# A change to a kernel

A Trainium2 kernel in raw Bass. Each change is traced through the code before it is run; then its result is given, and at the end why.

## The inputs

The reference program's inputs, by name, type and shape:

~~~text
x: float32 [1024, 512]
src: int32 [16384]
dst: int32 [16384]
L0_gnn_Wq: float32 [512, 512]
L0_gnn_bq: float32 [512]
L0_gnn_Wk: float32 [512, 512]
L0_gnn_bk: float32 [512]
L0_gnn_Wv: float32 [512, 512]
L0_gnn_bv: float32 [512]
L0_mix_W_in: float32 [512, 512]
L0_mix_b_in: float32 [512]
L0_mix_W_q: float32 [64, 4]
L0_mix_W_k: float32 [64, 4]
L0_mix_W_v: float32 [64, 64]
L0_mix_W_out: float32 [512, 512]
L0_mix_b_out: float32 [512]
L0_ffn_weight: float32 [512, 512]
L0_ffn_bias: float32 [512]
L1_gnn_Wq: float32 [2, 512, 512]
L1_gnn_bq: float32 [2, 512]
L1_gnn_Wk: float32 [2, 512, 512]
L1_gnn_Wv: float32 [2, 512, 512]
L1_gnn_Wo: float32 [2, 512, 512]
L1_gnn_bo: float32 [2, 512]
L1_gnn_W1: float32 [2, 256, 512]
L1_gnn_b1: float32 [2, 256]
L1_gnn_W2: float32 [2, 512, 256]
L1_gnn_b2: float32 [2, 512]
L1_gnn_g1: float32 [2, 512]
L1_gnn_beta1: float32 [2, 512]
L1_gnn_g2: float32 [2, 512]
L1_gnn_beta2: float32 [2, 512]
L1_gnn_ln_g: float32 [512]
L1_gnn_ln_b: float32 [512]
L1_mix_Wqkv: float32 [512, 1536]
L1_mix_Wout: float32 [512, 512]
L1_mix_bout: float32 [512]
L1_ffn_and_w1: float32 [160, 160]
L1_ffn_and_b1: float32 [160]
L1_ffn_and_w2: float32 [160, 160]
L1_ffn_and_b2: float32 [160]
L1_ffn_or_w1: float32 [160, 160]
L1_ffn_or_b1: float32 [160]
L1_ffn_or_w2: float32 [160, 160]
L1_ffn_or_b2: float32 [160]
L1_ffn_xor_w1: float32 [160, 160]
L1_ffn_xor_b1: float32 [160]
L1_ffn_xor_w2: float32 [160, 160]
L1_ffn_xor_b2: float32 [160]
~~~

## The kernel

This version passes the check below. Parts that the changes do not touch are left out, as marked.

~~~python
import numpy as np
import concourse.bass as bass
from concourse import mybir
from contextlib import ExitStack
N = 1024
D = 512
E = 16384
P = 128
TT = N // P
FC = D // P
EC = E // P
H = 8
DH = D // H
R = 4
L = 2
# ... lines 16 to 19 left out
EPS = 1e-5
NO_EDGE = -1e30
NEG = -1e6
MAGIC = 1.5 * 2.0 ** 23
GC = 2
NG = EC // GC
SHIFT = NG
RING = 8
UNITS = H * TT
LAG = 4
LAG0 = 2
# ... lines 31 to 54 left out
BETWEEN = [
    [("kxT", 0), ("v0", 0), ("xmT", 0), ("v0", 1)],
    [("kvT", 0), ("v0", 2), ("mixM", 0), ("v0", 3)],
    [("mixout", 0), ("mixout", 1), ("q0", 0)],
    [("mixout", 2), ("mixout", 3), ("q0", 1)],
    [("q0", 2)],
    [("q0", 3)],
# ... lines 62 to 67 stand in the diff
        for i in range(count):
            jobs.append(((name, i), engines[i % len(engines)]))
    A, V = "act", "dve"
    add("bounds", 1, [V])
    on_act = ("b0", "kq", "uc", "ekt", "kx", "qsT", "kxT", "kvT", "mixM")
    for job in BEFORE_COUNTS:
        jobs.append((job, A if job[0] in on_act else V))
    for t in range(TT):
        jobs.append((("counts", t), A))
        for job in BETWEEN[t]:
            jobs.append((job, A if job[0] in on_act else V))
    add("adjT", TT, [V, A])
    for n in range(TT + LAG0 + 1):
        if n == 7:
            add("wsum", 1, [V])
        if n < TT:
            jobs.append((("score0", n), V))
        if 0 <= n - LAG0 < TT:
# ... lines 86 to 96 stand in the diff
    add("den", 1, [V])
    jobs.extend([(("gv0", 0), V), (("gv0", 1), A)])
    add("zb", 4, [V])
    jobs.extend([(("gv0", 2), V), (("gv0", 3), A)])
    add("mixout1", 4, [V])
    for l in range(L):
        if l:
            add(f"gv{l}", 4, [V, A])
        for step, i in attention_order():
            engine = {"q": V, "k": V, "score": V, "turn": (V, A)[i % 2], "rsum": V, "rsum_bc": V, "agg": A}[step]
            jobs.append(((f"{step}{l}g", i), engine))
        add(f"wo{l}", FC, [V])
        add(f"h{l}", 2, [A])
        add(f"f{l}", FC, [V])
    add("gT", 4, [V])
    add("fT", 2, [V, A])
    add("hid", 2 * HG, [V, A])
    add("y", 2, [V, A])
    add("yT", 2, [V])
    return jobs
# ... lines 117 to 123 stand in the diff
COLS = {}
def _col(name, n):
    COLS[name] = (sum(w for _, w in COLS.values()), n)
for _n in ("bq", "bk", "b_in"):
    _col(_n, FC)
for _l in range(L):
# ... lines 130 to 136 left out
WSLOTS = 3
WEIGHTS = [("winT", 2), ("wqT", 0), ("wkT", 1), ("win", 0), ("wout", 1), ("ffn", 0)]
# ... lines 139 to 141 left out
WSLOT = dict(WEIGHTS)
# ... lines 143 to 147 left out
def build(nc, a, out):
# ... lines 149 to 153 left out
    with ctx:
        def sb(name, shape, dt=fp32):
            return ctx.enter_context(nc.sbuf_tensor(name, shape, dt))
        def sem(name):
            return ctx.enter_context(nc.semaphore(name))
        X = sb("X", [P, TT, D])
        xn_at = nc.sbuf_base
        XN = sb("XN", [P, TT, D])
# ... lines 162 to 174 left out
        PT = sb("PT", [P, 12288])
        KS = [KS0, nc.alloc_sbuf_tensor_at("KS1", [P, 2, N], fp32r, offset=pt_at + 4 * 10240)]
        sm_at = nc.sbuf_base
        SM = sb("SM", [P, 2, N])
# ... lines 179 to 188 left out
        mv = sb("mv", [P, TT, 2])
        rstd = sb("rstd", [P, TT])
# ... lines 191 to 193 left out
        tiny = sb("tiny", [P, 4])
# ... lines 195 to 224 left out
        def part(n, rows=P):
# ... lines 226 to 238 left out
        ek = part(256).rearrange("p (t n) -> p t n", t=TT)
        kxT = part(128).rearrange("p (c n) -> p c n", c=FC)
        xmT = part(128).rearrange("p (c n) -> p c n", c=FC)
        hm = part(128).rearrange("p (c n) -> p c n", c=FC)
        kvT = part(128).rearrange("p (c n) -> p c n", c=FC)
        kqT, kx = qz[0:97, 0:N], qz[0:32, N:N + D]
        mixM = QF[0:34, :]
        qsT = BC[:].rearrange("p a b -> p (a b)")[0:34, :]
# ... lines 247 to 252 stand in the diff
        KS1 = PT[:, 8704:8736].rearrange("p (c h) -> p c h", c=FC)
        selh = PT[:, 11392:11904].rearrange("p (c n) -> p c n", c=FC)
        blk = PT[:, 11264:11392]
        hm1 = PT[:, 11904:12032].rearrange("p (c n) -> p c n", c=FC)
        XTR, XTL = split_at("XTR", ag_at, [P, FC, N]), split_at("XTL", qs_at, [P, FC, N])
        WL = [split_at(f"WL{s}", w_at + 4 * FC * D * s, [P, FC, D]) for s in range(WSLOTS)]
        WKR = split_at("WKR", ks_at, [P, FC, D])
        ROUNDED = {"k1": WKR, "v1": WL[0], "q1": WKR, "gv0": WKR}
# ... lines 261 to 282 left out
        flags = ag[:, 576:608].rearrange("p (t j) -> p t j", t=TT)
        ysel = ag[:, 608:656].rearrange("p (t r k) -> p t r k", t=TT, r=2)
        pick = ag[:, 656:680].rearrange("p (t k) -> p t k", t=TT)
        res = ag[:, 688:704].rearrange("p (t r) -> p t r", t=TT)
        act_on = ag[:, 704:712]
# ... lines 288 to 294 stand in the diff
        idx_loaded, cols_loaded, bd_loaded, nib_loaded = (
            sem(n) for n in ("idx_loaded", "cols_loaded", "bd_loaded", "nib_loaded"))
        const_made, bd_cleared, blk_made, i16_made = (
            sem(n) for n in ("const_made", "bd_cleared", "blk_made", "i16_made"))
        pool_link, dve_link = sem("pool_link"), sem("dve_link")
        bounds_made, onehot_ready, onehot_used, mm_bounds = (
            sem(n) for n in ("bounds_made", "onehot_ready", "onehot_used", "minmax_made"))
        sums_made, bnd_made = sem("prefix_sums_made"), sem("bnd_made")
        v_loaded, mixrows_loaded, ones_row_made, x_var, x_std, x_shift_made = (
            sem(n) for n in ("v_loaded", "mixrows_loaded", "ones_row_made", "x_var", "x_std", "x_shift_made"))
        wq_rounded, m_rounded, m0_split, wv_rounded, wv_split, x0_rounded, keys_normed = (
            sem(n) for n in ("wq_rounded", "m_rounded", "m0_split", "wv_rounded", "wv_split", "x0_rounded", "keys_normed"))
        counts_floored, logs_taken, mask_made = sem("counts_floored"), sem("logs_taken"), sem("mask_made")
        negm_made, masked0, probs0 = sem("negm_made"), sem("masked0"), sem("probs0")
# ... lines 309 to 314 stand in the diff
            sem(n) for n in ("probs", "recips", "bn_ready", "state_ready", "act_chunk_ready"))
        q_rounded, q_split, k_rounded, sel_made = (sem(n) for n in ("q_rounded", "q_split", "k_rounded", "sel_made"))
        v0_rounded, q0_rounded, p0_rounded = (sem(n) for n in ("v0_rounded", "q0_rounded", "p0_rounded"))
        xT_rounded, w_rounded, w_split, x_whole, ffn_made, ffn_added, z_cleared = (
            sem(n) for n in ("xT_rounded", "w_rounded", "w_split", "x_whole", "ffn_made", "ffn_added", "z_cleared"))
        m1_rounded, q1_scaled_rounded, q1_scaled_split = (
            sem(n) for n in ("m1_rounded", "q1_scaled_rounded", "q1_scaled_split"))
        hid_ready, stored = sem("features_ready"), sem("stored")
        shift_added, out_summed, nibbles_added, hid_cleared, w1_split, sum_ready = (
            sem(n) for n in ("shift_added", "out_summed", "nibbles_added", "hid_cleared", "w1_split", "sum_coefficients_ready"))
# ... lines 325 to 331 stand in the diff
        def done(eng, name, i):
            eng.wait_ge(*evacuated(name, i))
        def col(name, c=None):
            at, w = COLS[name]
            return cols[:, at:at + w] if c is None else cols[:, at + c:at + c + 1]
        def wtile(name):
            return W[:, WSLOT[name], :].rearrange("p (k n) -> p k n", k=FC)
        def w_ready(eng, name):
            eng.wait_ge(w_loaded[WSLOT[name]], 16 * W_ROUND[name])
# ... lines 341 to 345 left out
        def turned(eng, copy_out, l, n):
            g = n // 4
            if g >= 2:
                eng.wait_ge(psum_full, INDEX[(f"agg{l}g", g - 2)] + 1)
            else:
                eng.wait_ge(psum_full, INDEX[("mixout1", 3) if l == 0 else ("agg0g", UNITS // 4 - 1)] + 1)
# ... lines 352 to 362 left out
        def _(sp):
# ... lines 364 to 367 left out
            def load_weight(name):
                s = WSLOT[name]
                if W_BEFORE[name]:
                    sp.wait_ge(psum_full, INDEX[LAST_USE[W_BEFORE[name]]] + 1)
# ... lines 372 to 408 left out
        def _(pool):
            links = [0]
            def link(ins):
                links[0] += 1
                ins.then_inc(pool_link, 1)
                pool.wait_ge(pool_link, links[0])
# ... lines 415 to 444 left out
            for i in range(TT + 2):
# ... lines 446 to 449 left out
                if i < TT:
                    done(pool, "adjT", 6)
                    done(pool, "adjT", 7)
                    if i >= 2:
                        pool.wait_ge(masked0, i - 1)
                        pool.wait_ge(mask_made, i - 1)
# ... lines 456 to 462 stand in the diff
            def rest_of_weight(n):
                name = SPLIT_WEIGHTS[n]
                pool.wait_ge(w_rounded, n + 1)
# ... lines 466 to 472 stand in the diff
            link(nc.gpsimd.memset(blk[DH:P, DH:P], 1.0))
            link(head_mask(hm1))
            link(nc.gpsimd.memset(selh, 0.0))
            s4 = selh.rearrange("k c (e m) -> k c e m", e=2)
# ... lines 477 to 479 left out
            for j in range(4):
                done(pool, "xT2", j)
                js = slice(2 * j * P, 2 * (j + 1) * P)
# ... lines 483 to 486 left out
            for t in range(TT):
                nc.gpsimd.tensor_tensor(X[:, t, :], X[:, t, :], row("L1_mix_bout"), ALU.add).then_inc(x1_biased, 1)
# ... lines 489 to 500 left out
            for l in range(L):
                for j in range(H):
                    done(pool, f"q{l}g", j)
                    if j >= 2:
                        pool.wait_ge(psum_full, INDEX[(f"score{l}g", 8 * j - 9)] + 1)
                    pool.wait_ge(q_rounded, H * l + j + 1)
                    nc.gpsimd.tensor_tensor(QS[:, j % 2, 1, :], QF[:], QS[:, j % 2, 0, :].bitcast(fp32),
                                            ALU.subtract).then_inc(q_split, 1)
            pool.wait_ge(psum_full, INDEX[(f"turn{L - 1}g", UNITS - 1)] + 1)
# ... lines 510 to 515 left out
            for t in range(TT):
                nc.gpsimd.tensor_tensor(X[:, t, :], X[:, t, :], row("L1_gnn_ln_b"), ALU.add).then_inc(shift_added, 1)
            pool.wait_ge(shift_added, TT)
            pool.wait_ge(psum_full, INDEX[(f"wo{L - 1}", 3)] + 1)
# ... lines 520 to 524 left out
            link(nc.gpsimd.tensor_scalar(W1r[:], W1s, 1.0, None, ALU.mult))
            nc.gpsimd.tensor_tensor(W1r[64:P, :], W1s[64:P, :], W1r[64:P, :].bitcast(fp32), ALU.subtract).then_inc(w1_split, 1)
        @block.scalar
        def _(act):
            def copy_out(dst, name, i, view=None):
                src = full(act, name, i)
                src = src if view is None else view(src)
                nc.scalar.activation(dst, src, ACT.Copy).then_inc(act_evacuated, 1)
# ... lines 533 to 544 stand in the diff
                nc.scalar.activation(ROUNDED[name][:], wtile(name), ACT.Copy).then_inc(w_rounded, 1)
            act.wait_ge(bd_cleared, 1)
            for at, name in ((0, "mk"), (64, "mq")):
                for e in range(2):
                    dst = bd_flat[e * DH:(e + 1) * DH, at + R * e:at + R * e + 4 * 104].rearrange("p (c x) -> p c x", x=104)[:, :, 0:R]
                    act.dma_start(dst, a[name].unsqueeze(1).broadcast_to([DH, FC, R])).then_inc(bd_loaded, 16)
            for e in range(2):
                act.dma_start(bdv[e * DH:(e + 1) * DH, e * DH:(e + 1) * DH], a["mv"]).then_inc(bd_loaded, 16)
            src = full(act, "wqk", 0)
            nc.scalar.activation(wqkR[:, :, 0:96], src[:, 0:384].rearrange("p (c n) -> p c n", c=FC), ACT.Copy).then_inc(wq_rounded, 1)
            copy_out(bcol, "b0", 0, lambda s: s[0:97, 0:1])
            src = full(act, "wc", 0)
            nc.scalar.activation(wqkR[:, :, 96], src[:, 0:FC], ACT.Copy).then_inc(wq_rounded, 1)
            for hf in range(2):
                half = slice(hf * 4, hf * 4 + 4)
                act.wait_ge(x_var, hf + 1)
                nc.scalar.activation(rstd[:, half], rstd[:, half], ACT.Sqrt).then_inc(x_std, 1)
                act.wait_ge(x_shift_made, hf + 1)
                for t in range(hf * 4, hf * 4 + 4):
                    nc.scalar.activation(XN[:, t, :], X[:, t, :], ACT.Identity, bias=xshift[:, t:t + 1],
                                         scale=rstd[:, t:t + 1]).then_inc(rows_normed, 1)
            for j in range(2):
                src = full(act, "M", j)
                nc.scalar.activation(MR[:, 2 * j:2 * j + 2, :], src.rearrange("p (c n) -> p c n", c=2), ACT.Copy,
                                     scale=float(D) ** -0.5).then_inc(m_rounded, 1)
            act.wait_ge(v_loaded, 16)
            nc.scalar.activation(WVR[:], wv0, ACT.Copy).then_inc(wv_rounded, 1)
            for j in range(4):
                src = full(act, "xT0", j).rearrange("p (c n) -> p c n", c=FC)
                nc.scalar.activation(X0R[:, :, 2 * j * P:2 * (j + 1) * P], src, ACT.Copy).then_inc(x0_rounded, 1)
            src = full(act, "kq", 0)
            done(act, "b0", 0)
            nc.scalar.activation(kqT, src[0:97, :], ACT.Identity, bias=bcol, scale=1.0).then_inc(act_evacuated, 1)
            src = full(act, "uc", 0)
            nc.scalar.activation(ucol, src[:, 0:FC], ACT.Copy, scale=float(D) ** -0.5).then_inc(act_evacuated, 1)
            act.wait_ge(keys_max_ready, 1)
            nc.scalar.activation(kqT[0:32, :], kqT[0:32, :], ACT.Exp, bias=kmax, scale=1.0, accum_out=ksum).then_inc(keys_exp, 1)
            act.wait_ge(queries_shifted, 1)
            nc.scalar.activation(ql, ql, ACT.Exp).then_inc(queries_exp, 1)
# ... lines 584 to 586 left out
            nc.scalar.activation(kx, src[0:32, 0:D], ACT.Copy, scale=krec).then_inc(act_evacuated, 1)
            copy_out(qsT[0:32, :], "qsT", 0, lambda s: s[0:32, :])
            four32 = lambda s: s[:, 0:128].rearrange("p (c n) -> p c n", c=FC)
            for t in range(TT):
                copy_out(MASK[:, t, :], "counts", t)
                for name, i in BETWEEN[t]:
# ... lines 593 to 598 left out
                    elif name == "v0":
                        src = full(act, "v0", i).rearrange("p (t d) -> p t d", t=2)
                        nc.scalar.activation(V0R[:, 2 * i:2 * i + 2, :], src, ACT.Copy).then_inc(v0_rounded, 1)
                    elif name == "q0":
                        src = full(act, "q0", i)
                        done(act, "uc", 0)
                        nc.scalar.activation(Q0R[:, i, :], src, ACT.Identity, bias=ucol[:, i:i + 1],
                                             scale=1.0).then_inc(q0_rounded, 1)
            for i in range(1, TT, 2):
                src = full(act, "adjT", i)
                nc.scalar.activation(adj0[:, i, :], src, ACT.Sign).then_inc(act_evacuated, 1)
            for n in range(TT + LAG0 + 1):
# ... lines 611 to 613 left out
                if n >= 1 and n - 1 < TT:
                    i = n - 1
                    act.wait_ge(masked0, i + 1)
                    nc.scalar.activation(SM[:, i % 2, :], SM[:, i % 2, :], ACT.Exp, bias=nm[:, i:i + 1], scale=-1.0,
                                         accum_out=ls[:, 0, i:i + 1]).then_inc(probs0, 1)
                i = n - LAG0
                if 0 <= i < TT:
                    if i >= 1:
# ... lines 622 to 643 stand in the diff
                act.wait_ge(kneg, j + 5)
                nc.scalar.activation(SM[:, j % 2, :], SM[:, j % 2, :], ACT.Exp).then_inc(kexp, 1)
            act.wait_ge(psum_full, INDEX[("q1", 3)] + 1)
            round_weight(3)
            act.wait_ge(psum_full, INDEX[("mixM1", 1)] + 1)
            for j in range(2):
                src = slot_of("mixM1", j).rearrange("p (t d) -> p t d", t=2)
                nc.scalar.activation(M1R[:, 2 * j:2 * j + 2, :], src, ACT.Copy).then_inc(m1_rounded, 1)
            copy_out(GV[:, 2:4, :], "gv0", 1, lambda s: s.rearrange("p (t d) -> p t d", t=2))
            for j in range(FC):
                done(act, "zb", j)
                nc.scalar.activation(Q1R[:, j, :], QT1[:, j, :], ACT.Copy).then_inc(q1_scaled_rounded, 1)
            copy_out(GV[:, 6:8, :], "gv0", 3, lambda s: s.rearrange("p (t d) -> p t d", t=2))
            for l in range(L):
                for j in (1, 3) if l else ():
                    copy_out(GV[:, 2 * j:2 * j + 2, :], f"gv{l}", j, lambda s: s.rearrange("p (t d) -> p t d", t=2))
                def exp_unit(n):
                    act.wait_ge(*evacuated(f"score{l}g", n))
                    pair, e, t = unit(n)
                    if n % 16 == 0 and n >= 32:
                        act.wait_ge(recips, H // 2 * l + pair - 1)
                    nc.scalar.activation(SMs[n % SMB], SMs[n % SMB], ACT.Exp, bias=nm[:, n % 8:n % 8 + 1], scale=-1.0,
                                         accum_out=ls[:, pair % 2, 2 * t + e:2 * t + e + 1]).then_inc(probs, 1)
# ... lines 667 to 672 left out
                for step, n in attention_order():
                    if step == "q":
                        if n >= 2:
                            act.wait_ge(psum_full, INDEX[(f"score{l}g", 8 * n - 9)] + 1)
                        done(act, f"q{l}g", n)
                        nc.scalar.activation(QS[:, n % 2, 0, :], QF[:], ACT.Copy).then_inc(q_rounded, 1)
                    elif step == "k":
                        if n >= 2:
                            act.wait_ge(psum_full, INDEX[(f"score{l}g", 16 * n - 17)] + 1)
# ... lines 682 to 684 left out
                        nc.scalar.activation(KS[n % 2][:, 0, :], src, ACT.Copy).then_inc(k_rounded, 1)
                    elif step == "score" and n >= 1:
                        exp_until(n - 1)
                    elif step == "turn":
                        exp_until(n)
                        if n % 2 == 1:
                            turned(act, copy_out, l, n)
                    elif step == "agg":
                        copy_out(AG[:, n // 4, n % 4 * 256:(n % 4 + 1) * 256], f"agg{l}g", n, lambda s: s[:, 0:256])
                def bn_third_chunk(n):
                    take_std(2 * n + 3, 0, FC - 1)
                    act.wait_ge(bn_ready, 2 * n + 1)
                    nc.scalar.activation(XT[:, 2, :], XT[:, 2, :], ACT.Identity, bias=bns[:, 6:7],
                                         scale=bns[:, 2:3]).then_inc(act_chunk_ready, 1)
                    take_std(2 * n + 4, FC - 1, FC)
                bn_third_chunk(2 * l)
                for c in range(2):
                    src = full(act, f"h{l}", c)
                    nc.scalar.activation(KR[:, c, :], src, ACT.Relu, bias=col(f"gb1{l}", c), scale=1.0).then_inc(act_evacuated, 1)
                bn_third_chunk(2 * l + 1)
            take_std(3 + 4 * L)
            take_std(4 + 4 * L)
            act.wait_ge(sum_ready, 1)
            for t in range(TT):
                nc.scalar.activation(X[:, t, :], X[:, t, :], ACT.Identity, bias=sumc[:, 1, t:t + 1],
                                     scale=sumc[:, 0, t:t + 1]).then_inc(out_summed, 1)
            o_v = out.rearrange("(t p) d -> p t d", p=P)
            act.wait_ge(out_summed, TT)
            act.dma_start(o_v[:, :, 112:D], X[:, :, 112:D]).then_inc(stored, 16)
            copy_out(FT[:, N:2 * N], "fT", 1)
            for i in range(1, 2 * HG, 2):
                src = full(act, "hid", i)
                nc.scalar.activation(HT[0:GU, i // 2, N:2 * N], src[0:GU, :], ACT.Relu).then_inc(act_evacuated, 1)
            copy_out(YS[:, N:2 * N], "y", 1)
            act.wait_ge(nibbles_added, 1)
            act.dma_start(o_v[:, :, 0:112], X[:, :, 0:112]).then_inc(stored, 16)
            act.wait_ge(stored, 32)
        @block.vector
        def _(dve):
            links = [0]
            def link(ins):
                links[0] += 1
# ... lines 727 to 738 stand in the diff
                links[0] += 1
            def stats_of(sources):
                sums = {}
                for t in range(TT + 1):
                    if t < TT:
                        nc.vector.bn_stats(st[:, t, :], sources(t)).then_inc(dve_link, 1)
                        links[0] += 1
                        sums[t] = links[0]
                    if t >= 1:
# ... lines 748 to 770 stand in the diff
            link(nc.vector.tensor_copy(drow_f, idx_i[:, 2 * P:3 * P]))
            nc.vector.tensor_reduce(cmin, drow_f, AX.X, ALU.min)
            link(nc.vector.tensor_reduce(cmax, drow_f, AX.X, ALU.max))
            nc.vector.tensor_copy(cm8[:, 0:8], cmin.broadcast_to([P, 8]))
            nc.vector.tensor_copy(cm8[:, 8:16], cmax.broadcast_to([P, 8])).then_inc(mm_bounds, 1)
            src = full(dve, "bounds", 0)
            nc.vector.tensor_reduce(glow, src[0:8, 0:P].rearrange("p (g c) -> p g c", c=GC), AX.X, ALU.min)
            nc.vector.tensor_reduce(ghigh, src[0:8, P:2 * P].rearrange("p (g c) -> p g c", c=GC), AX.X, ALU.max).then_inc(dve_evacuated, 1)
# ... lines 779 to 789 left out
            nc.vector.tensor_scalar(bnd[:, 2:3], src[0:8, 0:1], float(SHIFT), None, ALU.add).then_inc(dve_evacuated, 1)
# ... lines 791 to 795 left out
            def x_scale(hf):
# ... lines 797 to 799 left out
                nc.vector.scalar_tensor_tensor(xshift[:, half], mv[:, half, 0], -1.0, rstd[:, half],
                                               ALU.mult, ALU.mult).then_inc(x_shift_made, 1)
            for hf in range(2):
# ... lines 803 to 807 left out
                nc.vector.tensor_scalar(rstd[:, half], mv[:, half, 1], EPS, None, ALU.add).then_inc(x_var, 1)
# ... lines 809 to 824 left out
            for j in range(4):
                js = slice(2 * j * P, 2 * (j + 1) * P)
# ... lines 827 to 869 left out
            for t in range(TT):
                first = dve.value_load(bnd_i[t:t + 1, 0:1], min_val=0, max_val=NG - 1)
                end = dve.value_load(bnd_i[t:t + 1, 1:2], min_val=1, max_val=NG)
                before = dve.value_load(bnd_i[t:t + 1, 2:3], min_val=0, max_val=SHIFT + TT * NG)
                with dve.Fori(first, end) as g:
                    at = (g + before) % (RING // GC) * GC
# ... lines 876 to 883 left out
            for i in range(0, TT, 2):
                src = full(dve, "adjT", i)
                nc.vector.tensor_scalar(adj0[:, i, :], src, 1.0, None, ALU.min).then_inc(dve_evacuated, 1)
            for n in range(TT + LAG0 + 1):
                if n == 6:
# ... lines 889 to 891 left out
                    nc.vector.tensor_reduce(tiny[:, 1:2], wfl, AX.X, ALU.add, apply_absolute_value=True).then_inc(wstat, 1)
                if n == 7:
                    src = full(dve, "wsum", 0)
                    nc.vector.tensor_scalar(tiny[:, 2:3], src[:, 0:1], -1.0 / (D * D), None, ALU.mult).then_inc(wmean, 1)
                    nc.vector.tensor_scalar(tiny[:, 3:4], src[:, 1:2], 1.0 / (D * D), None, ALU.mult).then_inc(dve_evacuated, 1)
                if n < TT:
                    src = full(dve, "score0", n)
                    if n >= 2:
                        dve.wait_ge(psum_full, INDEX[("turn0", n - 2)] + 1)
                    else:
                        dve.wait_ge(*evacuated("adjT", 7))
                    nc.vector.scalar_tensor_tensor(SM[:, n % 2, :], src, crow[:, n:n + 1], adj0[:, n, :],
                                                   ALU.add, ALU.mult).then_inc(dve_evacuated, 1)
                    dve.wait_ge(*evacuated("score0", n))
                    dve.wait_ge(negm_made, n + 1)
                    nc.vector.tensor_tensor_reduce(out=SM[:, n % 2, :], in0=SM[:, n % 2, :], in1=negm[:, n % 2, :],
                                                   scale=-1.0, scalar=3e38, op0=ALU.add, op1=ALU.min,
                                                   accum_out=nm[:, n:n + 1]).then_inc(masked0, 1)
                i = n - LAG0
                if 0 <= i < TT:
                    src = full(dve, "turn0", i)
                    dve.wait_ge(p0_rounded, i + 1)
# ... lines 914 to 919 stand in the diff
                    src = full(dve, "attn0", i)
                    nc.vector.scalar_tensor_tensor(X[:, i, :], src[:, 0:D], rl[:, i:i + 1], X[:, i, :],
# ... lines 922 to 936 stand in the diff
                    dve.wait_ge(*evacuated("wsum", 0))
                if j >= 2:
                    dve.wait_ge(ffn_added, j - 1)
                nc.vector.scalar_tensor_tensor(y, src, tiny[:, 3:4], fb, ALU.mult, ALU.add).then_inc(dve_evacuated, 1)
                dve.wait_ge(*evacuated("ffn", j))
# ... lines 942 to 959 stand in the diff
            nc.vector.tensor_tensor(kvT1, src[:, 0:D].rearrange("p (c n) -> p c n", c=FC), blk4, ALU.mult)
            hm8 = hm1.rearrange("p c (h r) -> p c h r", r=R)[:, :, :, 0]
            nc.vector.tensor_tensor(KS1, src[:, D:D + 32].rearrange("p (c h) -> p c h", c=FC), hm8, ALU.mult).then_inc(dve_evacuated, 1)
            for j in range(4):
                if j == 0:
                    dve.wait_ge(psum_full, INDEX[("kv1", 0)] + 1)
                elu1(QT1[:, j, :], "q1", j, 4 + j)
            for j in range(2):
                src = two(full(dve, "mixM1", j))
                dve.wait_ge(m1_rounded, j + 1)
                nc.vector.tensor_tensor(M1L[:, 2 * j:2 * j + 2, :], src, M1R[:, 2 * j:2 * j + 2, :].bitcast(fp32),
                                        ALU.subtract).then_inc(dve_evacuated, 1)
# ... lines 972 to 974 left out
            nc.vector.reciprocal(zT[0:8, :], zT[0:8, :]).then_inc(dve_evacuated, 1)
            copy_out(GV[:, 0:2, :], "gv0", 0, two)
            for j in range(4):
                src = full(dve, "zb", j)
                nc.vector.tensor_tensor(QT1[:, j, :], QT1[:, j, :], src, ALU.mult).then_inc(dve_evacuated, 1)
            for j in range(4):
                dve.wait_ge(q1_scaled_rounded, j + 1)
                nc.vector.tensor_tensor(Q1L[:, j, :], QT1[:, j, :], Q1R[:, j, :].bitcast(fp32), ALU.subtract).then_inc(q1_scaled_split, 1)
            copy_out(GV[:, 4:6, :], "gv0", 2, two)
            dve.wait_ge(x1_biased, TT)
            for j in range(4):
                src = two(full(dve, "mixout1", j))
                nc.vector.tensor_tensor(X[:, 2 * j:2 * j + 2, :], src, X[:, 2 * j:2 * j + 2, :], ALU.add).then_inc(dve_evacuated, 1)
            def branch_and_norm(name, bias, g, be):
                for c in range(FC):
                    src = full(dve, name, c)
                    nc.vector.scalar_tensor_tensor(XT[:, c, :], src, col(bias, c), XT[:, c, :],
                                                   ALU.add, ALU.add).then_inc(dve_evacuated, 1)
# ... lines 993 to 999 left out
            def batchnorm(g, be, c0, c1):
                std(c1, c0)
                scale, shift = bns[:, c0:c1], bns[:, FC + c0:FC + c1]
# ... lines 1003 to 1012 left out
            for l in range(L):
# ... lines 1014 to 1016 left out
                for step, n in attention_order():
# ... lines 1018 to 1029 left out
                    elif step == "score":
# ... lines 1031 to 1035 left out
                        nc.vector.tensor_tensor_reduce(out=SMs[n % SMB], in0=src, in1=MASK[:, unit(n)[2], :],
                                                       scale=-1.0, scalar=-0.1 * NO_EDGE, op0=ALU.add, op1=ALU.min,
# ... lines 1038 to 1073 left out
            for n in range(TT + 3):
                t = n
                if t < TT:
# ... lines 1077 to 1079 left out
                    ins = nc.vector.scalar_tensor_tensor(SM[:, t % 2, 0:D], src, mv[:, t, 0:1], row("L1_gnn_ln_g"),
# ... lines 1081 to 1167 left out
        def _(pe):
            waited = {}
            def wait(s, v):
                if waited.get(id(s), 0) < v:
                    pe.wait_ge(s, v)
                    waited[id(s)] = v
            def begin(name, i):
                j = INDEX[(name, i)]
                if j >= 4:
                    wait(*evacuated(*JOBS[j - 4][0]))
                return slot_of(name, i)
# ... lines 1179 to 1183 left out
            def end(ins):
                ins.then_inc(psum_full, 1)
# ... lines 1186 to 1215 left out
            def split_token_major(name, wr, wl, jobs=range(4)):
                xt = "xT1" if name == "ffn" else "xT2"
                for j in jobs:
                    slot = begin(name, j)
                    need(xt, j)
                    for hf in range(2):
                        ts = slice((2 * j + hf) * P, (2 * j + hf + 1) * P)
                        dst = slot[:, hf * D:(hf + 1) * D]
                        if wl is None:
                            for k in range(FC):
                                mm(dst, XTR[:, k, ts], wr[:, k, :], k == 0, False)
                                last = mm(dst, XTL[:, k, ts], wr[:, k, :], False, k == FC - 1)
                        else:
                            last = parts(dst, lambda k: (XTR[:, k, ts], XTL[:, k, ts]), lambda k: (wr[:, k, :], wl[:, k, :]), FC)
                    end(last)
            def split_weight(name):
                wait(w_split, SPLIT_WEIGHTS.index(name) + 1)
                return ROUNDED[name], WL[WSLOT[name]]
# ... lines 1234 to 1248 stand in the diff
            mm(slot[0:8, 0:P], cm8[:, 0:8], ident[:], True, True)
            end(mm(slot[0:8, P:2 * P], cm8[:, 8:16], ident[:], True, True))
            def mixer_step(name, i):
                slot = begin(name, i)
                if name == "before":
# ... lines 1254 to 1286 left out
                elif name == "xT0":
                    pe.wait_ge(rows_normed, 2 * i + 2)
                    for c in range(FC):
                        for t in (2 * i, 2 * i + 1):
                            at = (2 * c + t % 2) * P
# ... lines 1292 to 1360 left out
            for t in range(TT):
                slot = begin("counts", t)
                first = pe.value_load(bnd_i[t:t + 1, 0:1], min_val=0, max_val=NG - 1)
# ... lines 1364 to 1367 left out
                with pe.Fori(first, end_) as g:
                    at = (g + before) % (RING // GC) * GC
# ... lines 1370 to 1387 left out
            for n in range(TT + LAG0 + 1):
# ... lines 1389 to 1401 left out
                if 0 <= i < TT:
                    slot = begin("turn0", i)
                    pe.wait_ge(probs0, i + 1)
                    for s in range(TT):
                        last = turn(slot[:, s * P:(s + 1) * P], SM[:, i % 2, s * P:(s + 1) * P])
                    end(last)
                i = n - LAG0 - 1
                if i >= 0:
                    slot = begin("attn0", i)
# ... lines 1411 to 1422 stand in the diff
            slot = begin("kv1", 0)
            for c in range(FC):
                cs = slice(c * P, (c + 1) * P)
                for t in range(TT):
                    mm(slot[:, cs], V1[:, t, cs], K1[:, t, cs], t == 0, t == TT - 1)
# ... lines 1428 to 1456 left out
            wait(q1_scaled_split, 4)
# ... lines 1458 to 1476 left out
            def both_heads(l, n):
                pair, _, t = unit(n)
# ... lines 1479 to 1499 left out
            for l in range(L):
# ... lines 1501 to 1505 left out
                for step, n in attention_order():
                    slot = begin(f"{step}{l}g", n)
                    if step == "q":
                        pair, hf = n // 2, n % 2
# ... lines 1510 to 1571 left out
            for i in range(2 * HG):
                slot = begin("hid", i)
                need("fT", i % 2)
                for hf in range(2):
                    at = i % 2 * N + hf * D
                    last = mm(slot[0:GU, hf * D:(hf + 1) * D], W1r[:, i // 2 * GU:(i // 2 + 1) * GU], FT[:, at:at + D], True, True)
                end(last)
            for j in range(2):
# ... lines 1580 to 1582 left out
                for hf in range(2):
                    at = j * N + hf * D
# ... lines 1585 to 1599 left out
    src, dst = g["src"].reshape(EC, P), g["dst"].reshape(EC, P)
# ... lines 1601 to 1638 left out
~~~

## The check

Each version is built for the chip and then run in the instruction-level simulator with its race detector on. The run must end, and the outputs must be finite and agree with the reference within bounds. A version can fail by a data race, a semaphore race, a deadlock, NaN or inf, wrong values, a read of memory that it has not written, or a refusal by the build. The simulator fills memory that was never written with NaN and refuses most reads of bytes that still belong to an earlier tile. The race detector takes semaphore waits and drains, with what follows from them, as order. Queue order serves between TensorE's matmuls and transposes, except in the row-tile case below; on another engine it does not order a compute instruction's write after an earlier compute instruction's read, whatever the distance. It also counts as data races, when nothing orders them, two engines on one PSUM bank and 32-partition quadrant, reads included; two matmuls from different row tiles of one tiling mode into one bank and quadrant; and two Pool instructions in which different Q7 cores both read or both write the same 16 partitions, the cores being counted from each operand's start partition. A wait on an engine's compute instruction covers its earlier compute instructions. Most reads of SBUF or PSUM bytes last written under another tensor's name are refused, padding included.

## Change 1, to the kernel above

~~~diff
--- before.py
+++ after.py
@@ -62,6 +62,9 @@
     [],
     [],
 ]
+AFTER_ATTN0 = [("xT1", 1), ("xT1", 2), ("ffn", 0), ("xT1", 3), ("ffn", 1), ("ffn", 2), ("ffn", 3),
+               ("xT2", 0), ("k1", 0), ("xT2", 1), ("v1", 0), ("k1", 1), ("xT2", 2), ("v1", 1), ("k1", 2),
+               ("xT2", 3), ("v1", 2), ("k1", 3), ("v1", 3)]
 def job_table():
     jobs = []
     def add(name, count, engines):
@@ -86,11 +89,10 @@
             jobs.append((("turn0", n - LAG0), V))
         if n - LAG0 >= 1:
             jobs.append((("attn0", n - LAG0 - 1), V))
-    add("xT1", FC, [V])
-    add("ffn", 4, [V])
-    add("xT2", FC, [V])
-    add("k1", 4, [V])
-    add("v1", 4, [A])
+        if n == TT + LAG0 - 1:
+            jobs.append((("xT1", 0), "dve_xT"))
+    for job in AFTER_ATTN0:
+        jobs.append((job, {"v1": A, "xT1": "dve_xT", "xT2": "dve_xT"}.get(job[0], V)))
     add("kv1", 1, [V])
     add("q1", 4, [V])
     add("mixM1", 2, [V])
@@ -117,7 +119,7 @@
 JOBS = job_table()
 INDEX = {name: j for j, (name, _) in enumerate(JOBS)}
 EVAC_COUNT = {}
-_seen = {"act": 0, "dve": 0}
+_seen = {"act": 0, "dve": 0, "dve_xT": 0}
 for _name, _engine in JOBS:
     _seen[_engine] += 1
     EVAC_COUNT[_name] = _seen[_engine]
@@ -247,6 +249,7 @@
         bcol, kmax, ksum, krec = tiny[0:97, 0:1], tiny[0:32, 1:2], tiny[0:32, 2:3], tiny[0:32, 3:4]
         ucol, crow = rl[:, 8:12], bns[:]
         xshift = nm[:]
+        XN1 = PT[:, 4096:8192].rearrange("p (t d) -> p t d", t=TT)
         K1 = PT[:, 0:4096].rearrange("p (t d) -> p t d", t=TT)
         V1 = PT[:, 4096:8192].rearrange("p (t d) -> p t d", t=TT)
         kvT1 = PT[:, 8192:8704].rearrange("p (c n) -> p c n", c=FC)
@@ -288,7 +291,8 @@
         oneh = ag[:, 768:1024].rearrange("p (t r n) -> p t r n", t=TT, r=2)
         sumc = ag[:, 1024:1040].rearrange("p (c t) -> p c t", c=2)
         yk = ag[:, 2048:2096].rearrange("p (t r k) -> p t r k", t=TT, r=2)
-        psum_full, dve_evacuated, act_evacuated = sem("psum_full"), sem("dve_evacuated"), sem("act_evacuated")
+        psum_full, dve_evacuated, act_evacuated, xT_evacuated = (
+            sem(n) for n in ("psum_full", "dve_evacuated", "act_evacuated", "xT_evacuated"))
         w_loaded = [sem(f"w_loaded{s}") for s in range(WSLOTS)]
         row_loaded = [sem(f"row_loaded{s}") for s in range(2)]
         x_loaded = [sem(f"x_loaded{j}") for j in range(4)]
@@ -309,6 +313,7 @@
         rows_normed, var_ready, std_ready = sem("rows_normed"), sem("var_ready"), sem("std_ready")
         keys_max_ready, keys_exp, queries_shifted, queries_exp, queries_normed = (
             sem(n) for n in ("keys_max_ready", "keys_exp", "queries_shifted", "queries_exp", "queries_normed"))
+        x2_var, x2_std, x2_shift_made = (sem(n) for n in ("x2_var", "x2_std", "x2_shift_made"))
         wstat, wsign, wmean, ffn_row = sem("w_sums"), sem("w_signs"), sem("w_mean"), sem("ffn_row_used")
         kneg, kexp, x1_biased = sem("min_ready"), sem("elu_exp"), sem("x1_biased")
         probs, recips, bn_ready, state_ready, act_chunk_ready = (
@@ -325,7 +330,7 @@
         slot_of = lambda name, i: psum[:, INDEX[(name, i)] % 4, :]
         def evacuated(name, i):
             engine = JOBS[INDEX[(name, i)]][1]
-            return (dve_evacuated if engine == "dve" else act_evacuated), EVAC_COUNT[(name, i)]
+            return {"dve": dve_evacuated, "act": act_evacuated, "dve_xT": xT_evacuated}[engine], EVAC_COUNT[(name, i)]
         def full(eng, name, i):
             eng.wait_ge(psum_full, INDEX[(name, i)] + 1)
             return slot_of(name, i)
@@ -456,7 +461,7 @@
                     nc.gpsimd.tensor_scalar(negm[:, i % 2, :], adj0[:, i, :], -NEG, NEG, ALU.mult, ALU.add).then_inc(negm_made, 1)
                     nc.gpsimd.tensor_scalar(KR[:, i % 2, :], MASK[:, i, :], 1.0, None, ALU.max).then_inc(counts_floored, 1)
                     link(nc.gpsimd.tensor_scalar(MASK[:, i, :], MASK[:, i, :], 0.5, NO_EDGE, ALU.is_lt, ALU.mult))
-            for j in range(4):
+            def add_ffn(j):
                 xs = X[:, 2 * j:2 * j + 2, :]
                 pool.wait_ge(ffn_made, j + 1)
                 nc.gpsimd.tensor_tensor(xs, xs, SM[:, j % 2, :].rearrange("p (t d) -> p t d", t=2), ALU.add).then_inc(ffn_added, 1)
@@ -466,7 +471,11 @@
                 nc.gpsimd.tensor_tensor(WL[WSLOT[name]][:], wtile(name), ROUNDED[name][:].bitcast(fp32),
                                         ALU.subtract).then_inc(w_split, 1)
             rest_of_weight(0)
+            add_ffn(0)
+            add_ffn(1)
+            add_ffn(2)
             rest_of_weight(1)
+            add_ffn(3)
             pool.wait_ge(rows_normed, 3 * TT)
             link(nc.gpsimd.memset(blk, 0.0))
             link(nc.gpsimd.memset(blk[0:DH, 0:DH], 1.0))
@@ -533,12 +542,11 @@
             def take_std(n, c0=0, c1=TT):
                 act.wait_ge(var_ready, n)
                 nc.scalar.activation(rstd[:, c0:c1], rstd[:, c0:c1], ACT.Sqrt).then_inc(std_ready, 1)
-            def round_xT(n):
-                for j in range(4):
-                    src = full(act, f"xT{n}", j).rearrange("p (c n) -> p c n", c=FC)
-                    if n == 2:
-                        act.wait_ge(psum_full, INDEX[("ffn", j)] + 1)
-                    nc.scalar.activation(XTR[:, :, 2 * j * P:2 * (j + 1) * P], src, ACT.Copy).then_inc(xT_rounded, 1)
+            def round_xT(n, j):
+                src = full(act, f"xT{n}", j).rearrange("p (c n) -> p c n", c=FC)
+                if n == 2:
+                    act.wait_ge(psum_full, INDEX[("ffn", j)] + 1)
+                nc.scalar.activation(XTR[:, :, 2 * j * P:2 * (j + 1) * P], src, ACT.Copy).then_inc(xT_rounded, 1)
             def round_weight(n):
                 name = SPLIT_WEIGHTS[n]
                 w_ready(act, name)
@@ -622,22 +630,44 @@
                         act.wait_ge(psum_full, INDEX[("attn0", i - 1)] + 1)
                     src = full(act, "turn0", i)
                     nc.scalar.activation(P0R[:].rearrange("p s n -> p (s n)"), src, ACT.Copy).then_inc(p0_rounded, 1)
-            act.wait_ge(wmean, 1)
-            wf = wtile("ffn")
-            nc.scalar.activation(WL[WSLOT["ffn"]][:], wf, ACT.Sign, bias=tiny[:, 2:3], scale=1.0).then_inc(wsign, 1)
-            take_std(1)
-            round_xT(1)
+                if n == TT:
+                    act.wait_ge(wmean, 1)
+                    wf = wtile("ffn")
+                    nc.scalar.activation(WL[WSLOT["ffn"]][:], wf, ACT.Sign, bias=tiny[:, 2:3], scale=1.0).then_inc(wsign, 1)
+                    take_std(1, 0, 6)
+            round_xT(1, 0)
+            round_xT(1, 1)
+            round_xT(1, 2)
+            take_std(2, 6, TT)
             act.wait_ge(mask_made, TT)
             round_weight(0)
+            round_xT(1, 3)
+            def normalise_pair(j):
+                pair = slice(2 * j, 2 * j + 2)
+                act.wait_ge(x2_var, j + 1)
+                nc.scalar.activation(rstd[:, pair], rstd[:, pair], ACT.Sqrt).then_inc(x2_std, 1)
+                act.wait_ge(x2_shift_made, j + 1)
+                for t in (2 * j, 2 * j + 1):
+                    nc.scalar.activation(XN[:, t, :], X[:, t, :], ACT.Identity, bias=xshift[:, t:t + 1],
+                                         scale=rstd[:, t:t + 1]).then_inc(rows_normed, 1)
+            def elu_exp(j):
+                act.wait_ge(kneg, j + 1)
+                nc.scalar.activation(SM[:, j % 2, :], SM[:, j % 2, :], ACT.Exp).then_inc(kexp, 1)
+            def copy_v1(j):
+                copy_out(V1[:, 2 * j:2 * j + 2, :], "v1", j, lambda s: s.rearrange("p (t d) -> p t d", t=2))
+            normalise_pair(0)
+            round_xT(2, 0)
             act.wait_ge(psum_full, INDEX[("ffn", 3)] + 1)
             round_weight(1)
-            take_std(2)
-            round_xT(2)
+            normalise_pair(1)
+            normalise_pair(2)
+            round_xT(2, 1)
+            normalise_pair(3)
             for j in range(4):
-                act.wait_ge(kneg, j + 1)
-                nc.scalar.activation(SM[:, j % 2, :], SM[:, j % 2, :], ACT.Exp).then_inc(kexp, 1)
-            for j in range(4):
-                copy_out(V1[:, 2 * j:2 * j + 2, :], "v1", j, lambda s: s.rearrange("p (t d) -> p t d", t=2))
+                elu_exp(j)
+                copy_v1(j)
+                if j < 2:
+                    round_xT(2, j + 2)
             act.wait_ge(psum_full, INDEX[("k1", 3)] + 1)
             round_weight(2)
             for j in range(4):
@@ -727,12 +757,15 @@
                 ins.then_inc(dve_link, 1)
                 dve.wait_ge(dve_link, links[0])
             rounds = [0]
+            def var(n_cols, first=0):
+                rounds[0] += 1
+                nc.vector.tensor_scalar(rstd[:, first:n_cols], mv[:, first:n_cols, 1], EPS, None, ALU.add).then_inc(var_ready, 1)
+            def inverse(n_cols, first=0):
+                dve.wait_ge(std_ready, rounds[0])
+                link(nc.vector.reciprocal(rstd[:, first:n_cols], rstd[:, first:n_cols]))
             def std(n_cols, first=0):
-                rounds[0] += 1
-                part = rstd[:, first:n_cols]
-                nc.vector.tensor_scalar(part, mv[:, first:n_cols, 1], EPS, None, ALU.add).then_inc(var_ready, 1)
-                dve.wait_ge(std_ready, rounds[0])
-                link(nc.vector.reciprocal(part, part))
+                var(n_cols, first)
+                inverse(n_cols, first)
             def row_stats(t, src):
                 link(nc.vector.bn_stats(st[:, t, :], src))
                 nc.vector.bn_aggr(mv[:, t, :], st[:, t, :]).then_inc(dve_link, 1)
@@ -748,23 +781,20 @@
                         dve.wait_ge(dve_link, sums[t - 1])
                         nc.vector.bn_aggr(mv[:, t - 1, :], st[:, t - 1, :]).then_inc(dve_link, 1)
                         links[0] += 1
-            def normalise():
-                dve.wait_ge(dve_link, links[0])
-                std(TT)
-                for t in range(TT):
-                    nc.vector.tensor_scalar(XN[:, t, :], X[:, t, :], mv[:, t, 0:1], rstd[:, t:t + 1],
+            def normalise(*tiles):
+                for t in tiles:
+                    nc.vector.tensor_scalar(XN1[:, t, :], X[:, t, :], mv[:, t, 0:1], rstd[:, t:t + 1],
                                             ALU.subtract, ALU.mult).then_inc(rows_normed, 1)
             def copy_out(dst, name, i, view=None):
                 src = full(dve, name, i)
                 src = src if view is None else view(src)
                 nc.vector.tensor_copy(dst, src).then_inc(dve_evacuated, 1)
             two = lambda s: s.rearrange("p (t d) -> p t d", t=2)
-            def rest_of_xT(n):
-                for j in range(4):
-                    js = slice(2 * j * P, 2 * (j + 1) * P)
-                    src = full(dve, f"xT{n}", j).rearrange("p (c n) -> p c n", c=FC)
-                    dve.wait_ge(xT_rounded, 4 * (n - 1) + j + 1)
-                    nc.vector.tensor_tensor(XTL[:, :, js], src, XTR[:, :, js].bitcast(fp32), ALU.subtract).then_inc(dve_evacuated, 1)
+            def rest_of_xT(n, j):
+                js = slice(2 * j * P, 2 * (j + 1) * P)
+                src = full(dve, f"xT{n}", j).rearrange("p (c n) -> p c n", c=FC)
+                dve.wait_ge(xT_rounded, 4 * (n - 1) + j + 1)
+                nc.vector.tensor_tensor(XTL[:, :, js], src, XTR[:, :, js].bitcast(fp32), ALU.subtract).then_inc(xT_evacuated, 1)
             dve.wait_ge(idx_loaded, 16)
             nc.vector.tensor_copy(dst_f, idx_i[:, 0:P])
             nc.vector.tensor_copy(src_f, idx_i[:, P:2 * P])
@@ -914,6 +944,9 @@
                     nc.vector.tensor_tensor(P0L[:].rearrange("p s n -> p (s n)"), src,
                                             P0R[:].rearrange("p s n -> p (s n)").bitcast(fp32), ALU.subtract).then_inc(dve_evacuated, 1)
                 i = n - LAG0 - 1
+                if i == 6:
+                    inverse(6)
+                    normalise(0, 1, 2, 3)
                 if i >= 0:
                     dve.wait_ge(probs0, i + 1)
                     link(nc.vector.reciprocal(rl[:, i:i + 1], ls[:, 0, i:i + 1]))
@@ -922,15 +955,32 @@
                                                    ALU.mult, ALU.add).then_inc(dve_evacuated, 1)
                     dve.wait_ge(*evacuated("attn0", i))
                     row_stats(i, X[:, i, :])
-            normalise()
-            rest_of_xT(1)
+                    dve.wait_ge(dve_link, links[0])
+                    if i == 5:
+                        var(6)
+                    if i == 6:
+                        normalise(4, 5)
+                        rest_of_xT(1, 0)
+            var(TT, 6)
+            rest_of_xT(1, 1)
+            inverse(TT, 6)
+            normalise(6, 7)
+            rest_of_xT(1, 2)
+            rest_of_xT(1, 3)
             row_ready(dve, "L0_ffn_bias")
             fb = row("L0_ffn_bias").unsqueeze(1).broadcast_to([P, 2, D])
             def ffn_stats(j):
+                pair = slice(2 * j, 2 * j + 2)
                 dve.wait_ge(ffn_added, j + 1)
                 for t in (2 * j, 2 * j + 1):
                     row_stats(t, X[:, t, :])
-            for j in range(4):
+                dve.wait_ge(dve_link, links[0])
+                nc.vector.tensor_scalar(rstd[:, pair], mv[:, pair, 1], EPS, None, ALU.add).then_inc(x2_var, 1)
+                dve.wait_ge(x2_std, j + 1)
+                link(nc.vector.reciprocal(rstd[:, pair], rstd[:, pair]))
+                nc.vector.scalar_tensor_tensor(xshift[:, pair], mv[:, pair, 0], -1.0, rstd[:, pair],
+                                               ALU.mult, ALU.mult).then_inc(x2_shift_made, 1)
+            def ffn_out(j):
                 y = two(SM[:, j % 2, :])
                 src = two(full(dve, "ffn", j))
                 if j == 0:
@@ -942,18 +992,29 @@
                 link(nc.vector.tensor_scalar(y, y, -1.0, 1.0, ALU.max, ALU.min))
                 link(nc.vector.tensor_scalar(y, y, 7.0, MAGIC, ALU.mult, ALU.add))
                 nc.vector.tensor_scalar(y, y, MAGIC, 1.0 / 7.0, ALU.subtract, ALU.mult).then_inc(ffn_made, 1)
-                if j >= 1:
-                    ffn_stats(j - 1)
-            ffn_stats(3)
-            normalise()
-            rest_of_xT(2)
             def elu1(dst, name, j, n):
                 src = full(dve, name, j)
                 nc.vector.tensor_scalar(SM[:, n % 2, :], src, 0.0, None, ALU.min).then_inc(kneg, 1)
                 dve.wait_ge(kexp, n + 1)
                 nc.vector.scalar_tensor_tensor(dst, src, 0.0, SM[:, n % 2, :], ALU.max, ALU.add).then_inc(dve_evacuated, 1)
-            for j in range(4):
+            def elu_k1(j):
                 elu1(K1[:, 2 * j:2 * j + 2, :].rearrange("p t d -> p (t d)"), "k1", j, j)
+            ffn_out(0)
+            ffn_out(1)
+            ffn_stats(0)
+            ffn_out(2)
+            rest_of_xT(2, 0)
+            ffn_stats(1)
+            ffn_out(3)
+            ffn_stats(2)
+            rest_of_xT(2, 1)
+            ffn_stats(3)
+            elu_k1(0)
+            rest_of_xT(2, 2)
+            elu_k1(1)
+            rest_of_xT(2, 3)
+            elu_k1(2)
+            elu_k1(3)
             dve.wait_ge(blk_made, 1)
             src = full(dve, "kv1", 0)
             blk4 = blk.unsqueeze(1).broadcast_to([P, FC, P])
@@ -1234,15 +1295,14 @@
             def turn(slot_part, src):
                 rows, n = src.shape[0], src.shape[1]
                 return nc.tensor.transpose(slot_part, src, ident[0:rows, 0:rows])
-            def xT(n):
-                for j in range(4):
-                    slot = begin(f"xT{n}", j)
-                    pe.wait_ge(rows_normed, TT * n + 2 * j + 2)
-                    for c in range(FC):
-                        for t in (2 * j, 2 * j + 1):
-                            at = (2 * c + t % 2) * P
-                            last = turn(slot[:, at:at + P], XN[:, t, c * P:(c + 1) * P])
-                    end(last)
+            def xT(n, j):
+                slot = begin(f"xT{n}", j)
+                pe.wait_ge(rows_normed, TT * n + 2 * j + 2)
+                for c in range(FC):
+                    for t in (2 * j, 2 * j + 1):
+                        at = (2 * c + t % 2) * P
+                        last = turn(slot[:, at:at + P], (XN1 if n == 1 else XN)[:, t, c * P:(c + 1) * P])
+                end(last)
             pe.wait_ge(const_made, 1)
             pe.wait_ge(mm_bounds, 1)
             slot = begin("bounds", 0)
@@ -1411,12 +1471,16 @@
                     need("v0", *range(4))
                     need("turn0", i)
                     end(parts(slot[:, 0:D], lambda s: (P0R[:, s, :], P0L[:, s, :]), lambda s: (V0R[:, s, :], V0L[:, s, :]), TT))
-            xT(1)
-            pe.wait_ge(wsign, 1)
-            split_token_major("ffn", WL[WSLOT["ffn"]], None)
-            xT(2)
-            for name in ("k1", "v1"):
-                split_token_major(name, *split_weight(name))
+                if i == TT - 2:
+                    xT(1, 0)
+            for name, j in AFTER_ATTN0:
+                if name in ("xT1", "xT2"):
+                    xT(int(name[-1]), j)
+                elif name == "ffn":
+                    wait(wsign, 1)
+                    split_token_major("ffn", WL[WSLOT["ffn"]], None, jobs=(j,))
+                else:
+                    split_token_major(name, *split_weight(name), jobs=(j,))
             pe.wait_ge(blk_made, 1)
             need("k1", 3)
             need("v1", 3)
~~~

### Trace

1. Hunks in order.
- `AFTER_ATTN0`: order of 19 jobs. `job_table`: `("xT1", 0)` goes between attn0 6 and attn0 7; xT jobs get engine key `dve_xT`; PSUM slots (index % 4) shift.
- `_seen`, `xT_evacuated`, `evacuated`: a third evacuation count.
- `XN1 = PT[:, 4096:8192]`, the same bytes and tensor as `V1`.
- Semaphores `x2_var`, `x2_std`, `x2_shift_made`.
- Pool: `add_ffn(0..2)`, `rest_of_weight(1)`, `add_ffn(3)`.
- ACT: ffn sign and `take_std(1, 0, 6)` at n == 8; per-j `round_xT`; `normalise_pair` writes XN; elu and v1 interleaved.
- DVE: `var`/`inverse`, early `normalise` into XN1, `ffn_stats` writing rstd and xshift (nm), a new sequence.
- PE: `xT(n, j)`, a loop over `AFTER_ATTN0`.

2. Job order against PE order. At n=9 the table gives turn0 7, attn0 6, xT1 0; n=10 gives attn0 7. PE at n=9 runs turn0 7, attn0 6, and `if i == TT - 2` (6) runs xT(1,0). These agree, and the rest comes from the same list. Let attn0 7 = a. Then xT1_1 a+1, xT1_2 a+2, ffn0 a+3, xT1_3 a+4, ffn1..3 a+5..a+7, xT2_0 a+8, k1_0 a+9, xT2_1 a+10, v1_0 a+11, k1_1 a+12, xT2_2 a+13, v1_1 a+14, k1_2 a+15, xT2_3 a+16, v1_2 a+17, k1_3 a+18, v1_3 a+19, kv1 a+20.

3. Do evacuation counts match issue order? On DVE, key `dve`: attn0 6, 7, ffn 0..3, k1 0..3, kv1; code order `ffn_out(0..3)`, `elu_k1(0..3)`. Key `dve_xT`: xT1 0..3, xT2 0..3, the code order. ACT: v1 0..3. They match. The separate count makes DVE's position of xT relative to ffn irrelevant.

4. Early normalisation. DVE n=8, i=5: row_stats(5), wait on dve_link, `var(6)` gives var_ready 1. ACT n=8: exp 7, turn0 6 rounding, wmean (made by DVE at n=7), sign, then `take_std(1, 0, 6)`. At n=9 DVE's turn0 7 needs p0_rounded 8, which ACT issues after that sqrt and after attn0 6 is full. Does this circle? PE attn0 6 needs only turn0 6 evacuated and V0. No. `inverse(6)` waits std_ready 1; normalise(0..3) brings rows_normed from 8 to 12; xT1_0 wants 10. attn0 6 is evacuated, normalise(4,5) gives 14, and rest_of_xT(1,0) waits xT_rounded 1, which ACT makes after its loop from xT1_0. PE's begin for xT1_0 needs turn0 6, and attn0 7 needs attn0 5: both done.

5. Tiles 6 and 7. ACT does round_xT(1,0), (1,1), (1,2), then `take_std(2, 6, TT)`. xT1_2 wants rows_normed 14, already reached. DVE: `var(TT, 6)`, rest_of_xT(1,1), `inverse(TT, 6)` on std_ready 2, normalise(6,7) to 16, rest_of_xT(1,2). xT1_3 wants 16 and attn0 7 evacuated. It closes. The later `take_std(2 * n + 3)` still follows two rounds.

6. The ffn part. PE ffn0 needs wsign and xT1_0. ACT: mask_made 8, round_weight(0), round_xT(1,3). Pool: rest_of_weight(0), then add_ffn(0), (1), (2). ffn_out(2) wants ffn_added 1 and ffn_out(3) wants 2; both come before Pool blocks on w_rounded 2. ffn_stats(0) gets x2_std from normalise_pair(0), which gives rows 18, and xT2_0 follows (its slot needs xT1_3 evacuated). round_xT(2,0) waits ffn 0; rest_of_xT(2,0) follows. ACT then waits ffn 3, needing only ffn0 evacuated and xT1_3; round_weight(1) releases Pool for add_ffn(3).

7. The middle trips. normalise_pair(1) needs x2_var 2, from ffn_stats(1). normalise_pair(2) needs x2_var 3, from ffn_stats(2) after ffn_out(3); ffn_added 3 precedes Pool's rest_of_weight(1). ACT round_xT(2,1) needs xT2_1: rows 20, ffn2 evacuated. DVE waits for it after ffn_stats(2), already released by pair 2's sqrt. ffn_stats(3) needs ffn_added 4 and x2_std 4; ACT is at normalise_pair(3). No cycle.

8. The tail. elu_k1(0) with elu_exp(0), then copy_v1(0): v1_0 needs ffn3 evacuated and w_split 2. round_xT(2,2): xT2_2 needs k1_0 evacuated, rows 22. DVE rest_of_xT(2,2), then elu_k1(1) with elu_exp(1); copy_v1(1) needs v1_1 (xT2_1 evacuated); round_xT(2,3) needs k1_2 issued (v1_0 and xT2_2 evacuated) and k1_1 evacuated. DVE rest_of_xT(2,3), elu_k1(2), elu_k1(3). v1_2 needs xT2_2; k1_3 needs v1_1; v1_3 needs k1_2; kv1 needs xT2_3. All are reached.

9. Is rows_normed a semaphore race, with DVE and ACT both incrementing? DVE's 16 end before x2_var 1 in DVE order, and ACT's 17th waits x2_var and x2_shift_made. ACT's first eight belong to mixer 0, long consumed. Each wait is met by one set of increments.

10. rstd, mv, nm. `tensor_scalar(rstd[:, pair], ...)` overwrites scalars that normalise read; for pair 3, normalise(6,7) → rows 16 → xT1_3 → ffn 3 → Pool → ffn_added orders it. row_stats leaves bn_aggr unwaited, but `dve.wait_ge(dve_link, links[0])` follows it before var. The `link` on reciprocal closes the same-engine read, which the Trainium skill's Vector page says a DRAIN does not make safe. xshift is nm; its last attention reader is exp 7, covered by probs0 8. ACT reads X after Pool's add through ffn_added and x2_var. Pool's later bias add to X waits rows_normed 24.

11. SM. ffn_out(2) waits ffn_added 1 before reusing SM 0. elu_k1(0) follows ffn_added 4. elu_k1(2) rewrites SM 0 after the first elu's read: kexp 2 implies kneg 2, issued after that read, and a wait covers earlier instructions. Ordered.

12. XTR and XTL. round_xT(2,j) waits `("ffn", j)`, and DVE's XTL write follows its xT_rounded. Each ffn j reads only its own 256 columns. Slots are two banks each, and DVE reads an xT slot only after ACT's rounding: no bank conflict.

13. XN1 against V1: copy_v1 waits psum_full of v1_0, after every xT1 turn in PE order; PE writes complete in order. XN by ACT comes after attn0 7. The name PT is kept for both.

14. What else holds PT[4096:8192], ag_at and qs_at while attn0 7 still reads P0 and V0? round_xT(1,0) now overlaps attn0 7. The placements of V0R, P0R, Q0R, X0R and adj0 are left out. If these bytes held operands of score0 or adj0, DVE has waited score0 7 and negm_made 8, so they would be free. The printed lines show no overlap with V0 or P0.

15. Weights. The in-place sign at n=8 waits wmean, which covers DVE's `wfl` reduction and PE's wsum. round_weight(1) writes WL[0] only after ffn 3. round_weight(2) waits k1 3 before WKR. Closed.

16. Weighing. No cycle, mismatched count or unordered reuse appears in the printed lines. The riskiest access is the early write of XN1, XTR and XTL beside attn0 7; XN1's reuse closes at the v1_0 psum_full wait, while the left-out placements keep some risk of a data race. The forecast is a pass.

Verdict before the run: it passes the check (chance of passing: 79 in 100).

### Result

The version passed the check. It also gave the right result on a Trainium2 chip.

## Why change 1 passed

A near version failed with a data race:

~~~text
RaceCondition: Single-core race (core 0)
READ(SM) without proper synchronization with prior op WRITE(SM) which is DVE instruction #445, but this READ is only synchronized with DVE instructions through #444.
[cut]
~~~

From that version to this one (the hunks that bear on the fault; 3 others are left out):

~~~diff
--- before.py
+++ after.py
@@ -91,7 +91,7 @@
             jobs.append((("attn0", n - LAG0 - 1), V))
         if n == TT + LAG0 - 1:
-            jobs.append((("xT1", 0), V))
+            jobs.append((("xT1", 0), "dve_xT"))
     for job in AFTER_ATTN0:
-        jobs.append((job, A if job[0] == "v1" else V))
+        jobs.append((job, {"v1": A, "xT1": "dve_xT", "xT2": "dve_xT"}.get(job[0], V)))
     add("kv1", 1, [V])
     add("q1", 4, [V])
@@ -120,5 +120,5 @@
 INDEX = {name: j for j, (name, _) in enumerate(JOBS)}
 EVAC_COUNT = {}
-_seen = {"act": 0, "dve": 0}
+_seen = {"act": 0, "dve": 0, "dve_xT": 0}
 for _name, _engine in JOBS:
     _seen[_engine] += 1
@@ -292,5 +292,6 @@
         sumc = ag[:, 1024:1040].rearrange("p (c t) -> p c t", c=2)
         yk = ag[:, 2048:2096].rearrange("p (t r k) -> p t r k", t=TT, r=2)
-        psum_full, dve_evacuated, act_evacuated = sem("psum_full"), sem("dve_evacuated"), sem("act_evacuated")
+        psum_full, dve_evacuated, act_evacuated, xT_evacuated = (
+            sem(n) for n in ("psum_full", "dve_evacuated", "act_evacuated", "xT_evacuated"))
         w_loaded = [sem(f"w_loaded{s}") for s in range(WSLOTS)]
         row_loaded = [sem(f"row_loaded{s}") for s in range(2)]
@@ -330,5 +331,5 @@
         def evacuated(name, i):
             engine = JOBS[INDEX[(name, i)]][1]
-            return (dve_evacuated if engine == "dve" else act_evacuated), EVAC_COUNT[(name, i)]
+            return {"dve": dve_evacuated, "act": act_evacuated, "dve_xT": xT_evacuated}[engine], EVAC_COUNT[(name, i)]
         def full(eng, name, i):
             eng.wait_ge(psum_full, INDEX[(name, i)] + 1)
@@ -792,5 +795,5 @@
                 src = full(dve, f"xT{n}", j).rearrange("p (c n) -> p c n", c=FC)
                 dve.wait_ge(xT_rounded, 4 * (n - 1) + j + 1)
-                nc.vector.tensor_tensor(XTL[:, :, js], src, XTR[:, :, js].bitcast(fp32), ALU.subtract).then_inc(dve_evacuated, 1)
+                nc.vector.tensor_tensor(XTL[:, :, js], src, XTR[:, :, js].bitcast(fp32), ALU.subtract).then_inc(xT_evacuated, 1)
             dve.wait_ge(idx_loaded, 16)
             nc.vector.tensor_copy(dst_f, idx_i[:, 0:P])
~~~

DVE issues its evacuations in a different order from the job table. `AFTER_ATTN0` has `("ffn", 0), ("xT1", 3)`, but the code calls `rest_of_xT(1, 3)` before `ffn_out(0)`. It also has `("ffn", 3)` before `("xT2", 0)`, while `rest_of_xT(2, 0)` precedes `ffn_out(3)`. `EVAC_COUNT` counts in table order, so it holds only where each semaphore's increments follow that order.

Here the xT jobs have the key `"dve_xT"` and `rest_of_xT` ends in `.then_inc(xT_evacuated, 1)`. Within each key the two orders agree, so `dve.wait_ge(*evacuated("ffn", j))` waits for the write of `y` just before it.

The near version put both kinds on `dve_evacuated`. ffn 0's count was then one too low, and the increment of `rest_of_xT(1, 3)` met it. The clamp `link(nc.vector.tensor_scalar(y, y, -1.0, 1.0, ...))` could read SM before the `scalar_tensor_tensor` had written it. The message fits: the write is #445, the read is ordered only through #444, likely the xT subtraction directly before. The pair is not named. ffn 3 had the same miscount.

The rule is in the code (a count names one instruction only if increments follow it) and in the Trainium skill's Vector page: a DRAIN does not make a same-engine read-after-write safe. The near version on a chip: not run.

The trace in hindsight. The forecast was right. Step 3 decided it: it compared table order with issue order per key and said the separate count makes the position of xT against ffn irrelevant, which is what the near version lacked. It did not name the SM read that this protects.

Step 9 is false in "DVE's 16 end before x2_var 1": DVE makes 8 increments, the ninth to the sixteenth; ACT makes the first 8 and the last 8, 24 in all. Its conclusion stands.

The slot and row counts of steps 2 and 4 to 8 recount correctly. Step 14 rested on left-out placements; step 15 took the order of `SPLIT_WEIGHTS` from lines not printed. The pass settles both for the simulator, and the chip run gave the right result.

To carry over. When jobs are interleaved and waits use counts computed from a job table, compare, for each semaphore, the table's order with the order in which the engine issues the increments. Look first at a wait that guards the same engine's next read of what it just wrote.
